# Re-planning of PSUM banks for the state read, the second value tile, the normalised transpose and the second hidden layer in the software-pipelined attention and FFN kernel

A Trainium2 kernel in raw Bass, reviewed for correctness before it was run.

## The reference

~~~python
import numpy as np
import jax
import jax.numpy as jnp
def _softmax(x, axis=-1):
    return jax.nn.softmax(x, axis=axis)
def _gelu(x):
    return jax.nn.gelu(x, approximate=True)
def _silu(x):
    return jax.nn.silu(x)
def _sigmoid(x):
    return jax.nn.sigmoid(x)
def _layernorm(x, axis=-1, eps=1e-05):
    m = jnp.mean(x, axis=axis, keepdims=True)
    v = jnp.var(x, axis=axis, keepdims=True)
    return (x - m) / jnp.sqrt(v + eps)
def _scatter_add(tgt, idx, src, axis=0):
    return tgt.at[idx].add(src)
def _segment_sum(src, seg, n):
    return jax.ops.segment_sum(src, seg, n)
kernel_name = 'mk_xattn_ffn_d1_seqx_r4_3c2c3c'
def setup_inputs(seed: int=0):
    np.random.seed(seed)
    _w = jnp.asarray
    def _rec_inputs():
        import jax
        import jax.numpy as jnp
        _rk = jax.random.key(seed)
        x = -0.0002928 + 1 * jax.random.normal(jax.random.fold_in(_rk, 1), (16, 256, 256), jnp.float32)
        _lenS = 256 - jax.random.randint(jax.random.fold_in(_rk, 7), (16,), 0, max(1, 256 // 4) + 1, jnp.int32)
        _lenS2 = 256 - jax.random.randint(jax.random.fold_in(_rk, 8), (16,), 0, max(1, 256 // 4) + 1, jnp.int32)
        _ctx_1024P = jax.random.normal(jax.random.fold_in(_rk, 11), (16, 16, 256), jnp.float32)
        _ctx_1024c = jax.random.dirichlet(jax.random.fold_in(_rk, 511), 0.3 * jnp.ones((16,), jnp.float32), (16, 256))
        _ctx_1024t = jnp.einsum('bsk,bkd->bsd', _ctx_1024c, _ctx_1024P)
        _ctx_1024t = _ctx_1024t * jax.lax.rsqrt(jnp.mean(jnp.square(_ctx_1024t)) + 1e-12) * 0.953939
        ctx_1024 = -1.39393e-06 + 0.999914 * (_ctx_1024t + 0.3 * jax.random.normal(jax.random.fold_in(_rk, 611), (16, 256, 256), jnp.float32))
        return (x, ctx_1024)
    x, ctx_1024 = _rec_inputs()
    def _L0_xattn_setup():
        import jax, jax.numpy as jnp
        import numpy as np
        B, S, DIM, NH = (2, 512, 256, 8)
        DH = DIM // NH
        GATE_SOFT_CAP = 15.0
        BACKEND_EPS = 5e-05
        NORM_EPS = 1e-06
        def _mlstm_parallel(q, k, v, i_pre, f_pre):
            log_fg = jax.nn.log_sigmoid(f_pre)
            lf_cs = jnp.cumsum(log_fg, axis=-1)
            lf = jnp.concatenate([jnp.zeros_like(lf_cs[..., :1]), lf_cs], axis=-1)
            log_d = lf[..., 1:, None] - lf[..., None, 1:] + i_pre[..., None, :]
            t_idx = jnp.arange(q.shape[2])
            mask = t_idx[:, None] >= t_idx[None, :]
            log_d = jnp.where(mask, log_d, -jnp.inf)
            m = jnp.max(log_d, axis=-1, keepdims=True)
            d_mat = jnp.exp(log_d - m)
            scores = jnp.einsum('bhtd,bhsd->bhts', q, k) * (1.0 / np.sqrt(DH))
            s_mat = scores * d_mat
            denom = jnp.maximum(jnp.abs(jnp.sum(s_mat, axis=-1, keepdims=True)), jnp.exp(-m)) + BACKEND_EPS
            return jnp.einsum('bhts,bhsd->bhtd', s_mat, v) / denom
        key = jax.random.key(seed)
        kq, kk, kv, kw = jax.random.split(key, 4)
        q = jax.random.normal(kq, (B, S, DIM), dtype=jnp.float32)
        k = jax.random.normal(kk, (B, S, DIM), dtype=jnp.float32)
        v = jax.random.normal(kv, (B, S, DIM), dtype=jnp.float32)
        ifgate_w = 0.02 * jax.random.normal(kw, (2 * NH, 3 * DIM), dtype=jnp.float32)
        ifgate_b = jnp.concatenate([jnp.full((NH,), -10.0, dtype=jnp.float32), jnp.linspace(3.0, 6.0, NH, dtype=jnp.float32)])
        outnorm_w = jnp.zeros((DIM,), dtype=jnp.float32)
        return {'q': q, 'k': k, 'v': v, 'ifgate_w': ifgate_w, 'ifgate_b': ifgate_b, 'outnorm_w': outnorm_w}
    _L0_xattn_all = _L0_xattn_setup()
    _L0_xattn_in = {k: v for k, v in _L0_xattn_all.items() if k in ('ifgate_w', 'ifgate_b', 'outnorm_w')}
    del _L0_xattn_all
    def _L0_ffn_setup():
        import jax, jax.numpy as jnp
        import numpy as np
        D_IN, D_HID = (256, 1024)
        def _ternary(key, shape):
            return jax.random.randint(key, shape, -1, 2).astype(jnp.float32)
        def _tlin(x, w, s):
            return jnp.einsum('bsi,oi->bso', x, w) * s
        key = jax.random.key(seed)
        ks = jax.random.split(key, 12)
        inv = lambda fan: 1.0 / np.sqrt(fan).astype(np.float32)
        return {'x': jax.random.normal(ks[0], (4, 512, D_IN), dtype=jnp.float32), 'w1_w': _ternary(ks[1], (D_HID, D_IN)), 'w1_s': jax.random.uniform(ks[2], (D_HID,), dtype=jnp.float32) * inv(D_IN), 'w2_w': _ternary(ks[3], (D_HID, D_IN)), 'w2_s': jax.random.uniform(ks[4], (D_HID,), dtype=jnp.float32) * inv(D_IN), 'h1_w': _ternary(ks[5], (D_HID, D_HID)), 'h1_s': jax.random.uniform(ks[6], (D_HID,), dtype=jnp.float32) * inv(D_HID), 'h2_w': _ternary(ks[7], (D_HID, D_HID)), 'h2_s': jax.random.uniform(ks[8], (D_HID,), dtype=jnp.float32) * inv(D_HID), 'w3_w': _ternary(ks[9], (D_IN, D_HID)), 'w3_s': jax.random.uniform(ks[10], (D_IN,), dtype=jnp.float32) * inv(D_HID)}
    _L0_ffn_all = _L0_ffn_setup()
    _L0_ffn_in = {k: v for k, v in _L0_ffn_all.items() if k in ('w1_w', 'w1_s', 'w2_w', 'w2_s', 'h1_w', 'h1_s', 'h2_w', 'h2_s', 'w3_w', 'w3_s')}
    del _L0_ffn_all
    return {'x': x, 'ctx_1024': ctx_1024, 'L0_xattn_ifgate_w': _L0_xattn_in['ifgate_w'], 'L0_xattn_ifgate_b': _L0_xattn_in['ifgate_b'], 'L0_xattn_outnorm_w': _L0_xattn_in['outnorm_w'], 'L0_ffn_w1_w': _L0_ffn_in['w1_w'], 'L0_ffn_w1_s': _L0_ffn_in['w1_s'], 'L0_ffn_w2_w': _L0_ffn_in['w2_w'], 'L0_ffn_w2_s': _L0_ffn_in['w2_s'], 'L0_ffn_h1_w': _L0_ffn_in['h1_w'], 'L0_ffn_h1_s': _L0_ffn_in['h1_s'], 'L0_ffn_h2_w': _L0_ffn_in['h2_w'], 'L0_ffn_h2_s': _L0_ffn_in['h2_s'], 'L0_ffn_w3_w': _L0_ffn_in['w3_w'], 'L0_ffn_w3_s': _L0_ffn_in['w3_s']}
def reference(x, ctx_1024, L0_xattn_ifgate_w, L0_xattn_ifgate_b, L0_xattn_outnorm_w, L0_ffn_w1_w, L0_ffn_w1_s, L0_ffn_w2_w, L0_ffn_w2_s, L0_ffn_h1_w, L0_ffn_h1_s, L0_ffn_h2_w, L0_ffn_h2_s, L0_ffn_w3_w, L0_ffn_w3_s):
    import jax
    import jax.numpy as jnp
    def _L0_xattn_ref(q, k, v, ifgate_w, ifgate_b, outnorm_w):
        import jax, jax.numpy as jnp
        import numpy as np
        B, S, DIM, NH = (2, 512, 256, 8)
        DH = DIM // NH
        GATE_SOFT_CAP = 15.0
        BACKEND_EPS = 5e-05
        NORM_EPS = 1e-06
        def _mlstm_parallel(q, k, v, i_pre, f_pre):
            log_fg = jax.nn.log_sigmoid(f_pre)
            lf_cs = jnp.cumsum(log_fg, axis=-1)
            lf = jnp.concatenate([jnp.zeros_like(lf_cs[..., :1]), lf_cs], axis=-1)
            log_d = lf[..., 1:, None] - lf[..., None, 1:] + i_pre[..., None, :]
            t_idx = jnp.arange(q.shape[2])
            mask = t_idx[:, None] >= t_idx[None, :]
            log_d = jnp.where(mask, log_d, -jnp.inf)
            m = jnp.max(log_d, axis=-1, keepdims=True)
            d_mat = jnp.exp(log_d - m)
            scores = jnp.einsum('bhtd,bhsd->bhts', q, k) * (1.0 / np.sqrt(DH))
            s_mat = scores * d_mat
            denom = jnp.maximum(jnp.abs(jnp.sum(s_mat, axis=-1, keepdims=True)), jnp.exp(-m)) + BACKEND_EPS
            return jnp.einsum('bhts,bhsd->bhtd', s_mat, v) / denom
        b, s, dim = q.shape
        gate_in = jnp.concatenate([q, k, v], axis=-1)
        pre = gate_in @ ifgate_w.T + ifgate_b
        pre = GATE_SOFT_CAP * jnp.tanh(pre / GATE_SOFT_CAP)
        i_pre = pre[..., :NH].transpose(0, 2, 1)
        f_pre = pre[..., NH:].transpose(0, 2, 1)
        qh = q.reshape(b, s, NH, DH).transpose(0, 2, 1, 3)
        kh = k.reshape(b, s, NH, DH).transpose(0, 2, 1, 3)
        vh = v.reshape(b, s, NH, DH).transpose(0, 2, 1, 3)
        h = _mlstm_parallel(qh, kh, vh, i_pre, f_pre)
        rrms = jax.lax.rsqrt(jnp.mean(h * h, axis=-1, keepdims=True) + NORM_EPS)
        gain = (1.0 + outnorm_w).reshape(1, NH, 1, DH)
        h = h * rrms * gain
        return h.transpose(0, 2, 1, 3).reshape(b, s, dim)
    def _L0_ffn_ref(x, w1_w, w1_s, w2_w, w2_s, h1_w, h1_s, h2_w, h2_s, w3_w, w3_s):
        import jax, jax.numpy as jnp
        import numpy as np
        D_IN, D_HID = (256, 1024)
        def _ternary(key, shape):
            return jax.random.randint(key, shape, -1, 2).astype(jnp.float32)
        def _tlin(x, w, s):
            return jnp.einsum('bsi,oi->bso', x, w) * s
        h = jax.nn.silu(_tlin(x, w1_w, w1_s)) * _tlin(x, w2_w, w2_s)
        h = jax.nn.gelu(_tlin(h, h1_w, h1_s), approximate=False)
        h = jax.nn.gelu(_tlin(h, h2_w, h2_s), approximate=False)
        return _tlin(h, w3_w, w3_s)
    x = x + _L0_xattn_ref(_layernorm(x, axis=-1), ctx_1024, ctx_1024, L0_xattn_ifgate_w, L0_xattn_ifgate_b, L0_xattn_outnorm_w)
    x = x + _L0_ffn_ref(_layernorm(x, axis=-1), L0_ffn_w1_w, L0_ffn_w1_s, L0_ffn_w2_w, L0_ffn_w2_s, L0_ffn_h1_w, L0_ffn_h1_s, L0_ffn_h2_w, L0_ffn_h2_s, L0_ffn_w3_w, L0_ffn_w3_s)
    return x
_drawn_inputs = setup_inputs
def setup_inputs(seed=0):
    import zlib
    import numpy as np
    out = dict(_drawn_inputs(seed))
    spreads = {'L0_xattn_outnorm_w': (0.0, 0.1)}
    factors = {}
    for name, (base, spread) in spreads.items():
        noise = np.random.default_rng([zlib.crc32(name.encode()), seed]).standard_normal(out[name].shape)
        drawn = base * np.exp(spread * noise) if base else spread * noise
        out[name] = jnp.asarray(drawn.astype(out[name].dtype))
    for name, factor in factors.items():
        out[name] = (out[name] * factor).astype(out[name].dtype)
    return out
~~~

## The kernel before

This version passed the check below.

Parts that the change does not touch are left out, as marked.

~~~python
from contextlib import ExitStack
import numpy as np
import concourse.bass as bass
from concourse import mybir
ALU = mybir.AluOpType
ACT = mybir.ActivationFunctionType
AX = mybir.AxisListType
F32 = mybir.dt.float32
F32R = mybir.dt.float32r
BF16 = mybir.dt.bfloat16
I32 = mybir.dt.int32
P = 128
BATCH, SEQ, DIM = 16, 256, 256
HEADS, DH = 8, 32
HID = 1024
TILES = SEQ // P
CH = DIM // P
KH = HID // P
ROWGRP = P // DH
DV = DH + 1
STRIP = 32
STRIPS = P // STRIP
CAP = 15.0
SCORE_SCALE = float(1.0 / np.sqrt(DH))
BACKEND_EPS, RMS_EPS, LN_EPS = 5e-05, 1e-06, 1e-05
MASKED = 1e30
RSQRT_SEED = 0x5F3759DF
W = 2
PAIRS = BATCH // W
NT = W * SEQ
Q = W * TILES
BH = W * HEADS
UNIT = 1024
# ... lines 34 to 38 left out
UNITS = UNIT_W3 + KH * DIM // UNIT
COLS = UNITS * UNIT
LOADS = ((0, 2), (0, 2), (1, 2), (1, 2), (1, 1), (1, 3), (2, 4), (2, 4), (3, 2))
LAYERS = 4
GELU = 4
STAGE = 4
RAW = 4
ROW_G, ROW_FLOOR, ROW_CHUNK = 0, 32, 64
ROWS = ROW_CHUNK + BH
GATE_COLS = ROW_FLOOR + BH
ROW_LOW = 64
SPLIT_COLS = ROW_LOW + GATE_COLS
SPLIT_WIDTH = SPLIT_COLS + HEADS
COMPARED_BEFORE_LAST = 6
RSQRT_STEPS = 11
NORM_STEPS = 3 + RSQRT_STEPS
MIX_STEPS = 8 + RSQRT_STEPS + 1
GATE_STEPS = 3
SCAN_STEPS = 6
RESIDUAL_STEPS = 3
MASK_STEPS = W * CH
EXP_STEPS = W * CH
SMAT_STEPS = W * ROWGRP
def build(nc, x, ctx_tok, ctx_t, gate_w, gate_b, outnorm_w, w_cols, scales, w3_s, out):
    with ExitStack() as stack:
        def sb(name, shape, dt=F32):
            return stack.enter_context(nc.sbuf_tensor(name, shape, dt))
        def sem(name):
            return stack.enter_context(nc.semaphore(name))
        x1_kept = nc.dram_tensor("x1_kept", [PAIRS, P, Q, DIM], F32, kind="Internal").ap()
        m_rows = nc.dram_tensor("m_rows", [BH, SEQ], F32, kind="Internal").ap()
# ... lines 70 to 118 left out
        ps_f = stack.enter_context(nc.psum_tensor("ps_f", [P, 4, NT], F32))
        ps_a = stack.enter_context(nc.psum_tensor("ps_a", [P, 4, NT], F32))
# ... lines 121 to 227 left out
        s_tail_out = [sem(f"s_tail_out{n}") for n in range(Q - 1)]
        def first(j):
            return isinstance(j, int) and j == 0
        def zT(j):
            return work[:, 0:CH] if first(j) else zT_buf[:]
        def ctxT(j):
            return work[:, CH:2 * CH] if first(j) else ctxT_buf[:]
        def plain(j):
            return j < W
        gate_low = decay[0:GATE_COLS, Q * DIM:Q * DIM + SEQ]
# ... lines 238 to 242 left out
        FIRST_WEIGHED = (2, 3, 0, 1)
        gained = work[:, CH:2 * CH].rearrange("p c n -> p (c n)")
        mixed = z[:].rearrange("p q d -> p (q d)")
        keys_part = zT_buf[0:GATE_COLS, 0, 0:SEQ]
        CENTRED = (2, 3)
        def gate_of(j):
            return ps_a[:, 3, 0:SEQ] if isinstance(j, int) and j == 1 else gate_out
        def x1_first(q):
            return ps_f[:, q, 0:DIM]
        def x_landed(j):
            return s_xin[j % 2], 16 * (j // 2 + j % 2)
        def spread_out(h):
            return ps_f[:, h // 2, h % 2 * SEQ:(h % 2 + 1) * SEQ]
        def score_out(j, b, rowgrp):
            return ps_f[:, rowgrp] if first(j) and b else ps_a[:, rowgrp]
        def value_out(j, b, t):
            if first(j):
                return (ps_f if b else ps_a)[:, 2 + t, 0:HEADS * DV]
            return ps_a[:, 2 + b, 0:HEADS * DV]
        def resident(i):
            return xs[i % 2] if isinstance(i, int) else xs[0]
        def turn_of(i):
            return 2 * i % 4 if isinstance(i, int) else 0
        def reuse(eng, semaphore, value):
            if not (isinstance(value, int) and value <= 0):
                eng.wait_ge(semaphore, value)
        def score_tiles(b):
            return decay[:, b * HEADS * SEQ:(b + 1) * HEADS * SEQ].rearrange("p (c r n) -> p c r n", c=CH, r=ROWGRP)
        def decay_of(b, h, t):
            at = ((b * HEADS + h) * TILES + t) * P
            return decay[:, at:at + P]
        ORDER = [u for n in range(N_W1) for u in (UNIT_W1 + n, UNIT_W2 + n)] + list(range(UNIT_H1, UNITS))
        PER_SLOT = [len(range(n, UNITS, STAGE)) for n in range(STAGE)]
        def weights_in(eng, layer):
            eng.wait_ge(s_wgt[layer], 16 * sum(n == layer for n, _ in LOADS))
        def unit_landed(i, u):
            q = ORDER.index(u)
# ... lines 280 to 293 left out
        def _(sp):
            def load_z(j):
                sp.wait_ge(s_zT, j)
                sp.dma_start(z[:], x[j]).then_inc(s_zin, 16)
            def load_ctxT(j):
# ... lines 299 to 350 left out
            load_v(0)
            sp.dma_start(gain_b[:], outnorm_w.to_broadcast([P, DIM])).then_inc(s_gain, 16)
            sp.dma_start(scl[:], scales).then_inc(s_scl, 16)
            keep_rows(1)
# ... lines 355 to 408 left out
        def _(pool):
# ... lines 410 to 416 left out
            def place_gate_weights():
# ... lines 418 to 420 left out
                src = gw_in.rearrange("p c (k g) -> p c k g", k=2)
                pool.tensor_copy(dst[:, 0:CH], src[:, 0:CH]).then_inc(s_gw_plain, 1)
                pool.tensor_tensor(dst[:, CH:2 * CH], src[:, CH:2 * CH], src[:, 2 * CH:3 * CH], ALU.add).then_inc(s_gw_plain, 1)
            def split_gate_weights():
                pool.memset(gw_split[:].bitcast(F32), 0.0).then_inc(s_gw_clear, 1)
                pool.tensor_copy(gw[:, 0:CH], gw_in[:, 0:CH]).then_inc(s_gw_whole, 1)
                pool.tensor_tensor(gw[:, CH:2 * CH], gw_in[:, CH:2 * CH], gw_in[:, 2 * CH:3 * CH], ALU.add).then_inc(s_gw_whole, 1)
                pool.wait_ge(s_gw_whole, 2)
                pool.wait_ge(s_gw_clear, 1)
                for k, r0 in enumerate((ROW_G, ROW_FLOOR)):
                    at = slice(HEADS + r0, 2 * HEADS + r0)
                    pool.tensor_copy(gw_split[:, :, at], gw[:, :, k * HEADS:(k + 1) * HEADS]).then_inc(s_gw_split, 1)
                pool.wait_ge(s_gw_split, 2)
                for k, r0 in enumerate((ROW_G, ROW_FLOOR)):
# ... lines 435 to 446 left out
            def first_gain():
# ... lines 448 to 450 left out
                for q, ready in enumerate((s_near_first, s_num_first, s_near, s_num)):
# ... lines 452 to 455 left out
                    dst = gained.rearrange("p (q h d) -> p q h d", q=Q, h=HEADS)[:, q]
                    pool.tensor_tensor(dst, src, gain, ALU.mult).then_inc(s_gained, 1)
            def split_keys_low(j):
                pool.wait_ge(s_keys_hi, j - W + 1)
                pool.tensor_tensor(keys_lo, ctxT(j), keys_hi.bitcast(F32), ALU.subtract).then_inc(s_keys_lo, 1)
            def split_normed_low(j):
                pool.wait_ge(s_zhi, j - W + 1)
                pool.tensor_tensor(normed_lo, zT(j), normed_hi.bitcast(F32), ALU.subtract).then_inc(s_zlo, 1)
            pool.memset(ident[:], 0.0).then_inc(s_ident, 1)
            pool.memset(head_mask[:], SCORE_SCALE).then_inc(s_ident, 1)
# ... lines 466 to 473 left out
            pool.affine_select(out=head_mask[:], in_=head_mask[:], compare_op=ALU.is_ge, fill=0.0, base=0,
                               pattern=[[0, CH], [-DH, ROWGRP], [0, DV]], channel_multiplier=1).then_inc(s_ident, 1)
            pool.wait_ge(s_ident, 7)
            pool.affine_select(out=head_mask[:], in_=head_mask[:], compare_op=ALU.is_ge, fill=0.0, base=DH - 1,
                               pattern=[[0, CH], [DH, ROWGRP], [0, DV]], channel_multiplier=-1).then_inc(s_ident, 1)
            place_gate_weights()
            pool.wait_ge(s_ident, 6)
# ... lines 481 to 486 left out
            pool.wait_ge(s_gain, 16)
            pool.tensor_scalar(gain_b[:], gain_b[:], 1.0, None, ALU.add).then_inc(s_gain, 1)
            first_gain()
            load_weights((5, 6, 7, 8))
# ... lines 491 to 494 left out
                if g < PAIRS:
                    split_keys_low(g)
                    split_normed_low(g)
            def general_path(i):
                pool.sem_inc(s_alone, 1)
            if_general(pool, general_path)
        @block.scalar
        def _(act):
            def split_keys(j):
                act.wait_ge(s_ctxT[j % 2], 16 * (j // 2) + 16)
                reuse(act, s_gate, j)
                if j >= 2:
                    act.wait_ge(s_mm, 2 * KH * (j - 2) + KH)
                act.activation(keys_hi, ctxT(j), ACT.Copy).then_inc(s_keys_hi, 1)
            def take_zT(j):
                source = ps_a[:, 0:CH]
                if first(j):
                    act.wait_ge(s_zT_first, 1)
                    act.activation(zT(j)[:, 0], source[:, 0], ACT.Copy).then_inc(s_zTe_first, 1)
                    act.wait_ge(s_zT, 1)
                    act.activation(zT(j)[:, 1], source[:, 1], ACT.Copy).then_inc(s_zTe, 1)
                    return
                act.wait_ge(s_zT, j + 1)
                act.activation(zT(j), source, ACT.Copy).then_inc(s_zTe, 1)
                if plain(j):
                    return
                reuse(act, s_gate, j)
                if j >= 2:
                    act.wait_ge(s_mm, 2 * KH * (j - 2) + KH)
                act.activation(normed_hi, source, ACT.Copy).then_inc(s_zhi, 1)
            def take_gate_low(j):
                act.wait_ge(s_gate, j + 1)
                act.activation(gate_low, gate_out[ROW_LOW:SPLIT_COLS], ACT.Copy).then_inc(s_gate_low, 1)
            def soft_cap(j):
                if plain(j):
                    act.wait_ge(s_gate, j + 1)
                else:
                    act.wait_ge(s_gate_sum, j - W + 1)
                act.activation(rows[0:GATE_COLS], gate_of(j)[0:GATE_COLS] if plain(j) else gate_sum, ACT.Tanh, bias=gb[:], scale=1.0 / CAP).then_inc(s_gact, 1)
            def softplus(j):
                act.preload_act_table_set("natural_log_exp_and_others")
                act.wait_ge(s_gact, GATE_STEPS * j + 1)
                if j >= 2:
                    act.wait_ge(s_num, j)
                if j == 1:
                    act.wait_ge(s_num, 1)
                act.activation(f_row, rows[ROW_FLOOR:GATE_COLS], ACT.Exp, scale=-CAP).then_inc(s_gact, 1)
                act.wait_ge(s_gact, GATE_STEPS * j + 2)
# ... lines 543 to 559 left out
            def first_decays(c):
                act.wait_ge(s_mask, 2 * c + 2)
                part = decay[:, c * ROWGRP * SEQ:(c + 1) * ROWGRP * SEQ]
                act.activation(part, part, ACT.Exp, scale=-1.0).then_inc(s_exp, 1)
            def masked_decays(bank):
                act.wait_ge(s_spread, HEADS // 2 + bank + 1)
                for h in (2 * bank, 2 * bank + 1):
                    for t in range(TILES):
# ... lines 568 to 572 left out
            def first_near(b, done):
# ... lines 574 to 576 left out
                squares = h_sq.rearrange("p (b t h d) -> p b t h d", b=W, t=TILES, h=HEADS)[:, b, 0]
                act.activation(squares, near.rearrange("p (h e) -> p h e", e=DV)[:, :, 0:DH], ACT.Square).then_inc(s_square, 1)
            def first_num_square():
                act.wait_ge(s_num, 1)
                squares = h_sq.rearrange("p (b t h d) -> p b t h d", b=W, t=TILES, h=HEADS)[:, :, 1]
                both = heads.rearrange("p (b t h) e -> p b t h e", b=W, t=TILES)[:, :, 1, :, 0:DH]
                act.activation(squares, both, ACT.Square).then_inc(s_square, 1)
            def take_near(j):
                dst = num[:].rearrange("p (b t e) -> p b t e", b=W, t=TILES)[:, :, 0]
                act.wait_ge(s_pv, Q * j + W)
                act.activation(dst, ps_a[:, 2:4, 0:HEADS * DV], ACT.Copy).then_inc(s_near, 1)
            def root(n, logs, v, y):
                act.wait_ge(s_var, n + 1)
# ... lines 590 to 604 left out
            def take_z2T(j):
                if first(j):
                    act.wait_ge(s_z2T_first, 1)
                    act.activation(z2_hi[:, 0], ps_a[:, 0], ACT.Copy).then_inc(s_z2hi_first, 1)
                    act.wait_ge(s_z2T, 1)
                    act.activation(z2_hi[:, 1], ps_a[:, 1], ACT.Copy).then_inc(s_z2hi, 1)
                    return
                act.wait_ge(s_z2T, j + 1)
                act.activation(z2_hi, ps_a[:, 0:CH], ACT.Copy).then_inc(s_z2hi, 1)
            def silu(i, m):
                bank = (turn_of(i) + 2 * m) % 4
                act.wait_ge(s_ab, KH * i + m + 1)
                act.activation(work[:, m % 2], ps_f[:, bank], ACT.Silu, scale=scl[:, 0, m:m + 1]).then_inc(s_silu, 1)
            def hi_1(i, m):
                act.wait_ge(s_hf, KH * i + m + 1)
                act.activation(h_hi[0][:, m], work[:, 2 + m % 2], ACT.Copy).then_inc(s_hi1, 1)
            def gelu(i, layer, m):
                n = 2 * KH * i + KH * layer + m
                act.wait_ge(s_mm, n + 1)
                if layer == 0 and m < GELU:
                    act.wait_ge(s_lo1, KH * i + KH)
                else:
                    act.wait_ge(s_lo, n - GELU + 1)
                act.activation(work[:, m % GELU], ps_f[:, (turn_of(i) + m) % 4], ACT.Gelu,
                               scale=scl[:, 2 + layer, m:m + 1]).then_inc(s_gelu, 1)
                act.wait_ge(s_gelu, n + 1)
                if layer == 1 and m == 4 and isinstance(i, int) and i + 2 < PAIRS:
                    act.wait_ge(s_gate, i + 3)
                act.activation(h_hi[1 - layer][:, m], work[:, m % GELU], ACT.Copy).then_inc(s_hi, 1)
            def batch(i, a_stage, g_stage):
                j, g = i + 1, i + 2
                for m in range(KH):
                    silu(i, m)
                    if m >= 1:
                        hi_1(i, m - 1)
                    if first(i) and m == 3:
                        take_cols(1)
                hi_1(i, KH - 1)
                if a_stage:
# ... lines 644 to 704 left out
        def _(dve):
# ... lines 706 to 769 left out
            def norm_1_apply(j):
                if plain(j):
                    dve.wait_ge(s_zT, j)
                norm_apply(j, xs[j] if plain(j) else z, z, s_z)
            def norm_2_stats(j, src):
# ... lines 775 to 777 left out
            def add_gate_low(j):
                dve.wait_ge(s_gate_low, j - W + 1)
                dve.tensor_tensor(gate_sum, gate_out[0:GATE_COLS], gate_low, ALU.add).then_inc(s_gate_sum, 1)
            def scan_f(j):
                dve.wait_ge(s_gact, GATE_STEPS * j + GATE_STEPS)
                n = SCAN_STEPS * j
                f = f_row
                dve.tensor_tensor_scan(f, f, f, 0.0, ALU.add, ALU.max).then_inc(s_scan, 1)
            def shift_g(j):
                n = SCAN_STEPS * j
                f = f_row
                dve.wait_ge(s_scan, n + 1)
                g = rows[ROW_G:ROW_G + BH]
                dve.scalar_tensor_tensor(g, g, CAP, f, ALU.mult, ALU.add).then_inc(s_scan, 1)
                dve.wait_ge(s_scan, n + 2)
            def scan_m(j):
# ... lines 794 to 802 left out
            def offsets(j):
# ... lines 804 to 807 left out
                dve.tensor_scalar(rows[ROW_CHUNK:ROWS, 0:P], g[:, 0:P], c, None, ALU.subtract).then_inc(s_scan, 1)
                dve.tensor_scalar(rows[ROW_CHUNK:ROWS, P:SEQ], m[:, P:SEQ], -1.0, c, ALU.mult, ALU.add).then_inc(s_scan, 1)
            def first_masks():
                dve.wait_ge(s_cols, 1)
# ... lines 812 to 837 left out
            def weigh_scores(j, b):
                for r in FIRST_WEIGHED if first(j) else range(ROWGRP):
                    dve.wait_ge(s_qk, W * j + b + 1)
                    dve.wait_ge(s_exp, EXP_STEPS * j + CH * (b + 1))
                    s = score_tiles(b)[:, :, r]
                    dve.scalar_tensor_tensor(s, score_out(j, b, r).rearrange("p (c n) -> p c n", c=CH), SCORE_SCALE, s, ALU.mult, ALU.mult)\
                       .then_inc(s_smat, 1)
            def take_state(j):
                dve.wait_ge(s_st, j + 1)
                mask = head_mask[:].rearrange("p c h d -> p (c h d)").rearrange("p (o n) -> p o n", o=1)\
                    .to_broadcast([P, W, HEADS * DV])
                dve.tensor_tensor(state[:].rearrange("p (b n) -> p b n", b=W), ps_a[:, 0:W, 0:HEADS * DV], mask, ALU.mult)\
                   .then_inc(s_state, 1)
            def take_far(j):
                dve.wait_ge(s_farmm, j + 1)
                far = state[:].rearrange("p (b h d) -> p b h d", b=W, d=DV)
                u = e_cols[:, 1, 1, :].rearrange("p (b h o) -> p b h o", b=W, o=1).to_broadcast([P, W, HEADS, DV])
                dve.tensor_tensor(far, ps_a[:, 0:W, 0:HEADS * DV].rearrange("p b (h d) -> p b h d", d=DV), u, ALU.mult)\
                   .then_inc(s_far, 1)
            def take_num(j):
                dve.wait_ge(s_far, j + 1)
                dve.wait_ge(s_pv, Q * j + Q)
                dst = num[:].rearrange("p (b t e) -> p b t e", b=W, t=TILES)[:, :, 1]
                dve.tensor_tensor(dst, ps_a[:, 2:4, 0:HEADS * DV], state[:].rearrange("p (b n) -> p b n", b=W), ALU.add)\
                   .then_inc(s_num, 1)
            def first_num(b):
                if b == 0:
                    dve.wait_ge(s_gw_split, 4)
                dve.wait_ge(s_far, 1)
                dve.wait_ge(s_pv, TILES * (b + 1))
                dst = num[:].rearrange("p (b t e) -> p b t e", b=W, t=TILES)[:, b, 1]
                far = state[:].rearrange("p (b n) -> p b n", b=W)[:, b]
                dve.tensor_tensor(dst, value_out(0, b, 1), far, ALU.add).then_inc(s_num if b else s_num_first, 1)
                dve.wait_ge(s_num if b else s_num_first, 1)
            def first_reduce(t):
                dve.wait_ge(s_square, W + t)
                squares = h_sq.rearrange("p (b t h d) -> p b t h d", b=W, t=TILES, h=HEADS)[:, :, t]
                sums = rms[:, 2].rearrange("p (b t h) -> p b t h", b=W, t=TILES)[:, :, t]
                link(s_lead, 0, dve.tensor_reduce(sums, squares, AX.X, ALU.add))
            def first_residual():
                dve.wait_ge(s_zT, 2)
                for q in range(Q):
                    at = slice(q * HEADS, (q + 1) * HEADS)
# ... lines 881 to 884 left out
            def keep_first_x1(half):
                dve.wait_ge(s_mixed, Q)
                dve.wait_ge(s_x1, Q)
                at = slice(half * TILES, (half + 1) * TILES)
                dve.tensor_tensor(xs[0][:, at], z[:, at], xs[0][:, at], ALU.add).then_inc(s_resid, 1 + half)
            def first_norm_2_stats():
                for q in range(Q):
# ... lines 892 to 896 left out
                link(s_lead, 0, last)
                dve.tensor_scalar(nw[:, 0, 0:Q], mv[:, :, 1], LN_EPS, None, ALU.add).then_inc(s_var, 1)
                dve.tensor_scalar(minus_mean[:], mv[:, :, 0], -1.0, None, ALU.mult).then_inc(s_mean, 1)
            def first_norm_2_apply():
# ... lines 901 to 905 left out
            def first_divide():
                total = heads[:, :, DH]
                dve.wait_ge(s_near, 1)
                dve.wait_ge(s_floor, 1)
                link(s_lead, 0, dve.scalar_tensor_tensor(den[:, 0], total, -1.0, total, ALU.mult, ALU.max))
                dve.scalar_tensor_tensor(den[:, 0], den[:, 0], BACKEND_EPS,
                                         floor[:].rearrange("p b t h -> p (b t h)"), ALU.add, ALU.max).then_inc(s_floored, 1)
                dve.wait_ge(s_floored, 1)
                link(s_lead, 0, dve.reciprocal(den[:, 1], den[:, 0]))
            def first_mix():
                link(s_lead, 0, dve.tensor_tensor(rms[:, 2], rms[:, 2], den[:, 1], ALU.mult))
                link(s_lead, 0, dve.scalar_tensor_tensor(rms[:, 2], rms[:, 2], 1.0 / DH, den[:, 1], ALU.mult, ALU.mult))
                dve.tensor_scalar(rms[:, 0], rms[:, 2], RMS_EPS, None, ALU.add).then_inc(s_var, 1)
                dve.wait_ge(s_root, 2)
                newton(rms, Q * HEADS)
                link(s_lead, 0, dve.tensor_tensor(den[:, 0], rms[:, 3], den[:, 1], ALU.mult))
            def mix_divide(j):
                count[s_mix] = 0
                base = MIX_STEPS * (j - 1)
                total = heads[:, :, DH]
                dve.wait_ge(s_near, j + 1)
                dve.wait_ge(s_num, j + 1)
                dve.wait_ge(s_floor, j + 1)
                link(s_mix, base, dve.scalar_tensor_tensor(den[:, 0], total, -1.0, total, ALU.mult, ALU.max))
# ... lines 930 to 1090 left out
            dve.memset(rows[:], 0.0).then_inc(s_cleared, 1)
            dve.memset(state[:, 0:2 * SEQ], 0.0).then_inc(s_cleared, 1)
            first_norm_stats(xs[0])
            first_norm_apply(0, xs[0], z, s_z_first)
# ... lines 1095 to 1130 left out
                norm_rsqrt(s_norm2, g)
                norm_2_apply(g, xs[0])
                take_z2T(g)
                batch(g, False, False)
            if_general(dve, general_path)
        @block.tensor
        def _(pe):
            def turn(src, to, done):
                for c in range(CH):
                    for q in range(Q):
                        last = pe.transpose(to[:, c, q * P:(q + 1) * P], src[:, q, c * P:(c + 1) * P], ident[:])
                last.then_inc(done, 1)
            def turn_z(j):
                pe.wait_ge(s_z, j)
                if j >= 2:
                    pe.wait_ge(s_num, j)
                else:
                    pe.wait_ge(s_far, j)
                turn(z, ps_a[:, 0:CH], s_zT)
            def turn_first(src, ready, half_done, done):
                for q in range(Q):
                    pe.wait_ge(ready, q + 1)
                    for c in range(CH):
                        last = pe.transpose(ps_a[:, c, q * P:(q + 1) * P], src[:, q, c * P:(c + 1) * P], ident[:])
                        if q == Q - 1:
                            last.then_inc(done if c else half_done, 1)
            def turn_z2(j):
                pe.wait_ge(s_z2, j)
                if isinstance(j, int) and 0 < j < PAIRS - 1:
                    pe.wait_ge(s_zhi, j)
                turn(z2, ps_a[:, 0:CH], s_z2T)
            def plain_gates(j, source, base):
                to = gate_of(j)[0:GATE_COLS]
                for c in range(CH):
# ... lines 1165 to 1184 left out
            def plain_gates_normed(j):
                if not first(j):
                    pe.wait_ge(s_zTe, j + 1)
                plain_gates(j, zT(j), 0).then_inc(s_gate, 1)
            def add_keys_part():
                pe.wait_ge(s_keys_kept, 1)
                pe.wait_ge(s_num_first, 1)
                pe.matmul(gate_of(1)[0:GATE_COLS], ident[0:GATE_COLS, 0:GATE_COLS], keys_part, start=True, stop=False)
            def first_x1_kept():
                pe.wait_ge(s_square, W)
                pe.wait_ge(s_num, 1)
                for q in range(Q):
                    pe.matmul(x1_first(q), ident[:], xs[0][:, q], start=True, stop=False)
# ... lines 1198 to 1210 left out
                            last.then_inc(s_z2T if c else s_z2T_first, 1)
            def spread_maxima(b, h0):
                for h in (h0, h0 + 1):
                    row = b * HEADS + h
                    last = pe.matmul(spread_out(h), ident[:, row:row + 1].to_broadcast([P, P]), state[:, SEQ:2 * SEQ],
                                     start=True, stop=b == 0)
                    if b:
                        later = future_half.rearrange("p (o n) -> p o n", o=1).to_broadcast([P, TILES, P])
                        last = pe.matmul(spread_out(h).rearrange("p (o n) -> p o n", o=TILES), ident_half, later,
                                         start=False, stop=True)
                last.then_inc(s_spread, 1)
            def gates(j):
                pe.wait_ge(s_gw_split, 4)
                pe.wait_ge(s_keys_lo, j - W + 1)
                pe.wait_ge(s_zTe, j + 1)
                pe.wait_ge(s_num, j)
                to = gate_out[0:SPLIT_COLS]
                for b in range(W):
                    at = slice(HEADS * (1 - b), HEADS * (1 - b) + SPLIT_COLS)
                    for c in range(CH):
                        for part in (keys_hi, keys_lo):
                            pe.matmul(to, gw_split[:, CH + c, at], part[:, c, b * SEQ:(b + 1) * SEQ],
                                      start=(b == 0 and c == 0 and part is keys_hi), stop=False)
                pe.wait_ge(s_zlo, j - W + 1)
                for b in range(W):
                    at = slice(HEADS * (1 - b), HEADS * (1 - b) + SPLIT_COLS)
                    for c in range(CH):
                        for part in (normed_hi, normed_lo):
                            last = pe.matmul(to, gw_split[:, c, at], part[:, c, b * SEQ:(b + 1) * SEQ], start=False,
                                             stop=(b == W - 1 and c == CH - 1 and part is normed_lo))
                last.then_inc(s_gate, 1)
# ... lines 1242 to 1246 left out
            def scores(j, b):
# ... lines 1248 to 1254 left out
                else:
                    pe.wait_ge(s_smat, SMAT_STEPS * j + ROWGRP)
                for t in range(TILES):
                    for c in range(CH):
# ... lines 1259 to 1264 left out
            def make_state(j):
                pe.wait_ge(s_kwt, j + 1)
                pe.wait_ge(s_smat, SMAT_STEPS * j + (ROWGRP if first(j) else SMAT_STEPS))
                for b in range(W):
                    for h in range(HEADS):
# ... lines 1270 to 1276 left out
                    last = pe.matmul(value_out(j, b, t)[strip, h * DV:(h + 1) * DV], decay_of(b, h, t)[:, strip],
                                     v_aug[:, b * TILES + t, h, :], start=True, stop=True)
                return last
            def first_values(b, part):
                pe.wait_ge(s_smat, ROWGRP * b + 2 * part + 2)
                for r in FIRST_WEIGHED[2 * part:2 * part + 2]:
                    for h in (r, r + ROWGRP):
                        for t in range(TILES):
                            if (b, part) == (0, 1):
                                last = pe.matmul(value_out(0, b, t)[:, h * DV:(h + 1) * DV], decay_of(b, h, t),
                                                 v_aug[:, b * TILES + t, h, :], start=True, stop=True)
                            else:
                                last = values_of_head(0, b, h, t)
                last.then_inc(s_pv, 1)
            def values(j, t, b):
                if t == 1:
                    pe.wait_ge(s_near, j + 1)
                for h in range(HEADS):
                    last = values_of_head(j, b, h, t)
                last.then_inc(s_pv, 1)
            def read_state(j):
                pe.wait_ge(s_state, j + 1)
                for b in range(W):
                    at = slice((b * TILES + 1) * P, (b * TILES + 2) * P)
                    for c in range(CH):
                        n = ROWGRP * DV
                        last = pe.matmul(ps_a[:, b, c * n:(c + 1) * n], zT(j)[:, c, at],
                                         state[:, (b * CH + c) * n:(b * CH + c + 1) * n], start=True, stop=True)
                last.then_inc(s_farmm, 1)
            def columns(u, col, width, as_is):
                if as_is:
                    slot = ORDER.index(u) % STAGE
                    return stage[:, slot * UNIT + col:slot * UNIT + col + width]
                return wgt[:, u * UNIT + col:u * UNIT + col + width]
            def moving(a, as_is):
                return a.bitcast(F32) if as_is else a
            def swiglu(i, m, as_is):
                bank = (turn_of(i) + 2 * m) % 4
                if m == 1:
                    reuse(pe, s_ysc, W * i)
                if m >= 2:
                    pe.wait_ge(s_hf, KH * i + m - 1)
# ... lines 1319 to 1323 left out
                        w = columns(base + m // per, (m % per * CH + c) * P, P, as_is)
                        pe.matmul(ps_f[:, bank + half], w, moving(z2_hi[:, c], as_is), start=(c == 0), stop=False)
                        last = pe.matmul(ps_f[:, bank + half], w, moving(z2_lo[:, c], as_is), start=False, stop=(c == CH - 1))
                last.then_inc(s_ab, 1)
            def first_swiglu():
                for part, landed in ((z2_hi, (s_z2hi_first, s_z2hi)), (z2_lo, (s_z2lo_first, s_z2lo))):
                    for c in range(CH):
                        pe.wait_ge(landed[c], 1)
                        for half, base in enumerate((UNIT_W1, UNIT_W2)):
                            last = pe.matmul(ps_f[:, half], columns(base, c * P, P, False), part[:, c],
                                             start=(part is z2_hi and c == 0), stop=(part is z2_lo and c == CH - 1))
                last.then_inc(s_ab, 1)
            def hidden(i, layer, m, ks, as_is):
                group = KH * layer + m
                unit = UNIT_H1 + group
                bank = (turn_of(i) + m) % 4
                if ks[0] == 0:
                    if as_is:
                        pe.wait_ge(*unit_landed(i - PAIRS, unit))
                    if group < 4:
                        pe.wait_ge(s_hf, KH * i + 7 + group // 2)
                    else:
                        pe.wait_ge(s_gelu, 2 * KH * i + group - 3)
                for k in ks:
                    if m < 2:
                        if layer == 0:
                            pe.wait_ge(s_lo1, KH * i + k + 1)
                        else:
                            pe.wait_ge(s_lo, 2 * KH * i + k + 1)
                    w = columns(unit, k * P, P, as_is)
                    pe.matmul(ps_f[:, bank], w, moving(h_hi[layer][:, k], as_is), start=(k == 0), stop=False)
                    last = pe.matmul(ps_f[:, bank], w, moving(h_lo[layer][:, k], as_is), start=False, stop=(k == KH - 1))
                if ks[-1] == KH - 1:
                    last.then_inc(s_mm, 1)
            def hidden_layer(i, layer, as_is, between, within, after):
                for k in range(KH - 1):
                    for m in range(2):
                        hidden(i, layer, m, (k,), as_is)
# ... lines 1362 to 1370 left out
            def count_inexact():
                pe.wait_ge(s_inexact_sum, 1)
                pe.matmul(ps_a[0:1, 0, 0:1], inexact_sum[:], ones[:], start=True, stop=True).then_inc(s_inexact_all, 1)
            def project(i, as_is, final):
                per = UNIT // DIM
# ... lines 1376 to 1403 left out
            def batch(i, a_stage, g_stage, as_is=False, last=False):
# ... lines 1405 to 1422 left out
                        make_state(j)
                        values(j, 0, 0)
                        values(j, 0, 1)
                def after_3(m):
                    if g_stage and m == 2:
                        gates(g)
                    if a_stage and m == 7:
                        turn_z2(j)
                    if g_stage and m == 7:
                        turn_rows(g)
                def within_2(m):
                    if a_stage and m == 7:
                        read_state(j)
                        values(j, 1, 0)
                        values(j, 1, 1)
                def between_2(k):
                    pass
                def between_3(k):
                    if g_stage and k == 3:
                        turn_z(g)
                def within_3(m):
                    pass
                weights_in(pe, 1)
                hidden_layer(i, 0, as_is, between_2, within_2, after_2)
                weights_in(pe, 2)
                hidden_layer(i, 1, as_is, between_3, within_3, after_3)
                weights_in(pe, 3)
                project(i, as_is, last)
            def keep_clock(products, bank):
                for _ in range(products):
                    pe.matmul(bank[:, 0:P], ident[:], ident[:], start=True, stop=True)
            def keep_clock_wide(products, bank):
                moving_in = ident[:].rearrange("p (o n) -> p o n", o=1).to_broadcast([P, NT // P, P])
                for _ in range(products):
                    pe.matmul(bank.rearrange("p (o n) -> p o n", o=NT // P), ident[:], moving_in, start=True, stop=True)
# ... lines 1458 to 1473 left out
            for bank in range(HEADS // 2):
                pe.wait_ge(s_mask, bank + 1)
                spread_maxima(1, 2 * bank)
                if bank == 1:
# ... lines 1478 to 1501 left out
def kernel(x, ctx_1024, L0_xattn_ifgate_w, L0_xattn_ifgate_b, L0_xattn_outnorm_w, L0_ffn_w1_w, L0_ffn_w1_s, L0_ffn_w2_w,
# ... lines 1503 to 1534 left out
    args = {n: nc.dram_tensor(n, a.shape, F32, kind="ExternalInput").ap() for n, a in arrays.items()}
    out = nc.dram_tensor("out", (PAIRS, P, Q, DIM), F32, kind="ExternalOutput").ap()
# ... lines 1537 to 1540 left out
~~~

## The change

The change removes stalls in the attention stage that is woven into the FFN matmuls. For every pair after the first, the second tile's value products move to banks 0 and 1 of `ps_a`. They then need not wait for `take_near`, and from the third pair on the transposed normalised input goes to banks 2 and 3. The state read for batch element 0 borrows a bank of `ps_f` that layer 0 has finished with, and batch element 1 uses spare columns of `ps_a`. Layer 1 visits its banks in the order 0, 1, 3, 2 so that the borrowed bank is claimed last, and `turn_z` moves forward into layer 0.

~~~diff
--- before.py
+++ after.py
@@ -257,9 +257,17 @@
             return ps_f[:, rowgrp] if first(j) and b else ps_a[:, rowgrp]
         def value_out(j, b, t):
             if first(j):
                 return (ps_f if b else ps_a)[:, 2 + t, 0:HEADS * DV]
-            return ps_a[:, 2 + b, 0:HEADS * DV]
+            return ps_a[:, b if t else 2 + b, 0:HEADS * DV]
+        def zT_out(j):
+            return ps_a[:, 0:CH] if plain(j) else ps_a[:, 2:2 + CH]
+        FAR = CH * ROWGRP * DV
+        FAR_PART = ROWGRP * DV
+        def far_bank(j):
+            return (turn_of(j - 1) + 2) % 4
+        def hidden_bank(i, layer, m):
+            return (turn_of(i) + ((0, 1, 3, 2) if layer else (0, 1, 2, 3))[m % 4]) % 4
         def resident(i):
             return xs[i % 2] if isinstance(i, int) else xs[0]
         def turn_of(i):
             return 2 * i % 4 if isinstance(i, int) else 0
@@ -506,9 +514,9 @@
                 if j >= 2:
                     act.wait_ge(s_mm, 2 * KH * (j - 2) + KH)
                 act.activation(keys_hi, ctxT(j), ACT.Copy).then_inc(s_keys_hi, 1)
             def take_zT(j):
-                source = ps_a[:, 0:CH]
+                source = zT_out(j)
                 if first(j):
                     act.wait_ge(s_zT_first, 1)
                     act.activation(zT(j)[:, 0], source[:, 0], ACT.Copy).then_inc(s_zTe_first, 1)
                     act.wait_ge(s_zT, 1)
@@ -624,9 +632,9 @@
                 if layer == 0 and m < GELU:
                     act.wait_ge(s_lo1, KH * i + KH)
                 else:
                     act.wait_ge(s_lo, n - GELU + 1)
-                act.activation(work[:, m % GELU], ps_f[:, (turn_of(i) + m) % 4], ACT.Gelu,
+                act.activation(work[:, m % GELU], ps_f[:, hidden_bank(i, layer, m)], ACT.Gelu,
                                scale=scl[:, 2 + layer, m:m + 1]).then_inc(s_gelu, 1)
                 act.wait_ge(s_gelu, n + 1)
                 if layer == 1 and m == 4 and isinstance(i, int) and i + 2 < PAIRS:
                     act.wait_ge(s_gate, i + 3)
@@ -849,17 +857,25 @@
                 dve.tensor_tensor(state[:].rearrange("p (b n) -> p b n", b=W), ps_a[:, 0:W, 0:HEADS * DV], mask, ALU.mult)\
                    .then_inc(s_state, 1)
             def take_far(j):
                 dve.wait_ge(s_farmm, j + 1)
+                if not first(j):
+                    far = state[:].rearrange("p (b h d) -> p b h d", b=W, d=DV)
+                    u = e_cols[:, 1, 1, :].rearrange("p (b h o) -> p b h o", b=W, o=1).to_broadcast([P, W, HEADS, DV])
+                    dve.tensor_tensor(far[:, 0], ps_f[:, far_bank(j), 0:FAR].rearrange("p (h d) -> p h d", d=DV), u[:, 0], ALU.mult)
+                    parts = ps_a[:, 0:CH, FAR:FAR + FAR_PART].rearrange("p c (h d) -> p c h d", d=DV)
+                    dve.tensor_tensor(far[:, 1].rearrange("p (c h) d -> p c h d", c=CH), parts,
+                                      u[:, 1].rearrange("p (c h) d -> p c h d", c=CH), ALU.mult).then_inc(s_far, 1)
+                    return
                 far = state[:].rearrange("p (b h d) -> p b h d", b=W, d=DV)
                 u = e_cols[:, 1, 1, :].rearrange("p (b h o) -> p b h o", b=W, o=1).to_broadcast([P, W, HEADS, DV])
                 dve.tensor_tensor(far, ps_a[:, 0:W, 0:HEADS * DV].rearrange("p b (h d) -> p b h d", d=DV), u, ALU.mult)\
                    .then_inc(s_far, 1)
             def take_num(j):
                 dve.wait_ge(s_far, j + 1)
                 dve.wait_ge(s_pv, Q * j + Q)
                 dst = num[:].rearrange("p (b t e) -> p b t e", b=W, t=TILES)[:, :, 1]
-                dve.tensor_tensor(dst, ps_a[:, 2:4, 0:HEADS * DV], state[:].rearrange("p (b n) -> p b n", b=W), ALU.add)\
+                dve.tensor_tensor(dst, ps_a[:, 0:W, 0:HEADS * DV], state[:].rearrange("p (b n) -> p b n", b=W), ALU.add)\
                    .then_inc(s_num, 1)
             def first_num(b):
                 if b == 0:
                     dve.wait_ge(s_gw_split, 4)
@@ -1142,12 +1158,12 @@
                 last.then_inc(done, 1)
             def turn_z(j):
                 pe.wait_ge(s_z, j)
                 if j >= 2:
-                    pe.wait_ge(s_num, j)
+                    pe.wait_ge(s_near, j)
                 else:
                     pe.wait_ge(s_far, j)
-                turn(z, ps_a[:, 0:CH], s_zT)
+                turn(z, zT_out(j), s_zT)
             def turn_first(src, ready, half_done, done):
                 for q in range(Q):
                     pe.wait_ge(ready, q + 1)
                     for c in range(CH):
@@ -1222,9 +1238,9 @@
             def gates(j):
                 pe.wait_ge(s_gw_split, 4)
                 pe.wait_ge(s_keys_lo, j - W + 1)
                 pe.wait_ge(s_zTe, j + 1)
-                pe.wait_ge(s_num, j)
+                pe.wait_ge(s_zhi, j - W + 1)
                 to = gate_out[0:SPLIT_COLS]
                 for b in range(W):
                     at = slice(HEADS * (1 - b), HEADS * (1 - b) + SPLIT_COLS)
                     for c in range(CH):
@@ -1288,20 +1304,26 @@
                             else:
                                 last = values_of_head(0, b, h, t)
                 last.then_inc(s_pv, 1)
             def values(j, t, b):
-                if t == 1:
-                    pe.wait_ge(s_near, j + 1)
                 for h in range(HEADS):
                     last = values_of_head(j, b, h, t)
                 last.then_inc(s_pv, 1)
             def read_state(j):
                 pe.wait_ge(s_state, j + 1)
+                if not first(j):
+                    pe.wait_ge(s_gelu, 2 * KH * (j - 1) + 7)
                 for b in range(W):
                     at = slice((b * TILES + 1) * P, (b * TILES + 2) * P)
                     for c in range(CH):
                         n = ROWGRP * DV
-                        last = pe.matmul(ps_a[:, b, c * n:(c + 1) * n], zT(j)[:, c, at],
+                        if first(j):
+                            to = ps_a[:, b, c * n:(c + 1) * n]
+                        elif b == 0:
+                            to = ps_f[:, far_bank(j), c * n:(c + 1) * n]
+                        else:
+                            to = ps_a[:, c, FAR:FAR + n]
+                        last = pe.matmul(to, zT(j)[:, c, at],
                                          state[:, (b * CH + c) * n:(b * CH + c + 1) * n], start=True, stop=True)
                 last.then_inc(s_farmm, 1)
             def columns(u, col, width, as_is):
                 if as_is:
@@ -1335,16 +1357,18 @@
                 last.then_inc(s_ab, 1)
             def hidden(i, layer, m, ks, as_is):
                 group = KH * layer + m
                 unit = UNIT_H1 + group
-                bank = (turn_of(i) + m) % 4
+                bank = hidden_bank(i, layer, m)
                 if ks[0] == 0:
                     if as_is:
                         pe.wait_ge(*unit_landed(i - PAIRS, unit))
                     if group < 4:
                         pe.wait_ge(s_hf, KH * i + 7 + group // 2)
                     else:
-                        pe.wait_ge(s_gelu, 2 * KH * i + group - 3)
+                        pe.wait_ge(s_gelu, 2 * KH * i + (group - 2 if layer == 1 and m == 2 else group - 3))
+                    if layer == 1 and m == 3 and isinstance(i, int) and i + 1 < PAIRS:
+                        pe.wait_ge(s_far, i + 2)
                 for k in ks:
                     if m < 2:
                         if layer == 0:
                             pe.wait_ge(s_lo1, KH * i + k + 1)
@@ -1434,13 +1458,14 @@
                     if a_stage and m == 7:
                         read_state(j)
                         values(j, 1, 0)
                         values(j, 1, 1)
+                    if g_stage and m == 7:
+                        turn_z(g)
                 def between_2(k):
                     pass
                 def between_3(k):
-                    if g_stage and k == 3:
-                        turn_z(g)
+                    pass
                 def within_3(m):
                     pass
                 weights_in(pe, 1)
                 hidden_layer(i, 0, as_is, between_2, within_2, after_2)
~~~

## The check

The check is the build for the chip, then a run in the instruction-level simulator with its race detector on. The run must end, and the outputs must be finite and agree with the reference within bounds. The ways it can end:

A. it passes
B. a data race: two accesses to the same memory (SBUF, PSUM or DRAM) that nothing orders, a PSUM bank conflict among them
C. a semaphore race: a wait that different increments can meet, or an increment or clear that is not ordered with a wait and can change what the wait sees
D. deadlock or hang: instructions wait on each other for ever, whether the build finds the cycle, the simulator stops, or the run times out
E. NaN or inf turns up in an output or on the way
F. wrong values: finite, but they differ from the reference by more than the check allows
G. a read of memory that was never written or still holds another tile's data, or an access out of bounds
H. the build refuses the kernel: no space, an operand or instruction that the hardware rules do not allow, or a check of the builder such as low-precision accumulation
I. the chip stops the program with an error

## The review, before the run

The riskiest area is the new placement of far and value products for j ≥ 1.

**`ps_f` loan.** `far_bank(j)` is `turn_of(i) + 2` with i = j − 1, the bank layer 0 used for m = 6. `pe.wait_ge(s_gelu, 2 * KH * (j - 1) + 7)` covers gelu n = 6. Group 7, left open around `within_2(7)`, lies in relative bank 3. Layer 1 takes bank 2 only at m = 3, behind `s_gelu` ≥ 8 and `pe.wait_ge(s_far, i + 2)`. Safe.

**Layer 1 order.** The group at m = 2 now lands in bank 3, last used by n = 7. Its wait becomes `group - 2` = 8, which is right. Groups 14 and 15 wait for 11 and 12, which are n = 10 and n = 11 in the same permuted banks. `gelu` and `hidden` share `hidden_bank`. Banks 0 and 1 keep their places, so the later `s_ysc` reuse is unaffected.

**Banks 2 and 3 of `ps_a`.** `turn_z(g)` waits for `s_near` ≥ g, so `take_near(j)` has finished reading. `gates(g)` waits for `s_zTe` and `s_zhi`, so both ACT reads of the transpose are done. `zT_buf` is overwritten only after `s_zT`, which follows `read_state(j)` in PE order. Safe.

**Banks 0 and 1 of `ps_a`.** `read_state` waits for `s_state`, so `take_state` has finished. `take_num` waits for `s_pv` and `s_far`. `turn_z2(j)` follows through `s_z2`. These are safe.

One pair remains. `read_state(j)` puts batch element 1 in `ps_a[:, c, FAR:FAR + n]`, columns 264 to 395 of banks 0 and 1, and increments `s_farmm`. PE then runs `values(j, 1, 0)` and `values(j, 1, 1)`, which write `ps_a[:, b, 0:264]`, the same two banks.

Meanwhile DVE, released by `s_farmm`, reads `parts = ps_a[:, 0:CH, FAR:FAR + FAR_PART]` on all 128 partitions. `values` has lost its only wait and never waits for `s_far`. `take_far` waits only for `s_farmm`, which fires before the value products. Nothing orders the PE writes against this DVE read.

The columns are disjoint, but the Trainium skill's page "PSUM — Partial Sum Buffer" says that two engines on one bank and 32-partition quadrant collide even at different columns. The previous version kept take_far in banks 0 and 1 and these values in banks 2 and 3.

The overlap is wide. Each `values` call issues products for eight heads in strips, dozens of small matmuls. The first `take_far` operation covers 264 elements of `ps_f`, only a few hundred nanoseconds, before the second reads the contested banks. This pattern first occurs at j = 1 and recurs for every later pair. It deserves the least trust; a wait for `s_far` ≥ j + 1 before the second-tile products would close it.

**Written bits.** A `start=True` value product clears bits, not far data, and no open accumulation group shares those banks. Values survive.

**Deadlock.** PE now waits for `s_z` ≥ g before group 7 of layer 0 completes. If DVE placed `norm_1_apply(g)` after the low part of n = 7, this would hang. That order is not shown. The input can be loaded as soon as the preceding transpose is done, so an earlier place is likely. Where `g_stage` holds, the `s_far` wait at m = 3 follows `gates`, which formerly required the even later `s_num`.

**Shapes and numerics.** 264 + 132 = 396 fits a 512-column bank. Splitting `u` and `far` by `(c h)` matches `(b * CH + c) * n`. Each tensor_tensor has one PSUM input. The arithmetic is unchanged. `s_far` sits on the second DVE operation, and in-order execution covers the first.

A 15%, B 67%, C 2%, D 9%, E 1%, F 3%, G 1%, H 1%, I 1%

Forecast: B

## The result

The version failed with a data race.

~~~text
PsumBankConflict: PSUM bank conflict (core 0): DVE READ(ps_a) and the earlier PE WRITE(ps_a) both use PSUM bank 4, partitions 0-31, and nothing orders them: the earlier instruction is PE instruction #576 and engine DVE is only synchronized with PE instructions through #563. Two engines may not access one 2048-byte PSUM bank within the same 32-partition quadrant at the same time, reads included and whether or not their bytes overlap (here partitions 0-31 on PE and 0-127 on DVE): the bank is one single-ported RAM per partition and the hardware does not arbitrate. On trn2 the NEFF runs to completion and NRT reports TRAINIUM_NC_ERROR_TYPE_PSUM_COLLISION (NRT_EXEC_COMPLETED_WITH_ERR, code 1004), a colliding read can return corrupted data and a colliding Activation or DVE write is mostly dropped; measured for every pairing of a PE write, an Activation read or write and a DVE read or write in one block, clean across quadrants and across banks. Order the two with a semaphore wait, or put them on different banks. (neuron-cc's scheduler fences such pairs, in a pass concourse does not run; Tile serializes the accesses to each PSUM bank.)
Prior Instruction I-5262 :  PE Matmult out=[dt.float32@ps_a_set+99:[[2048, 32], [1, 33]]] in=[dt.float32@v_aug_set+363:[[1056, 128], [1, 33]], dt.float32@decay_set+896:[[4096, 128], [1, 32]]] start_tensor_calc=True stop_tensor_calc=True tile_size=(128, 32) tile_position=(0, 0) 
Current Instruction I-2358 : DVE TensorTensor out=[dt.float32@state_set+264:[[528, 128], [1, 264]]] in=[dt.float32@ps_a_set+264:[[2048, 128], [512, 2], [1, 132]], dt.float32@e_cols_set+56:[[64, 128], [1, 8], [0, 33]]] op=AluOpType.mult  update:S[s_far]++1
~~~

## The repair

A later version passed the same check. Against the failing version:

~~~diff
--- before.py
+++ after.py
@@ -856,18 +856,19 @@
                     .to_broadcast([P, W, HEADS * DV])
                 dve.tensor_tensor(state[:].rearrange("p (b n) -> p b n", b=W), ps_a[:, 0:W, 0:HEADS * DV], mask, ALU.mult)\
                    .then_inc(s_state, 1)
             def take_far(j):
                 dve.wait_ge(s_farmm, j + 1)
                 if not first(j):
                     far = state[:].rearrange("p (b h d) -> p b h d", b=W, d=DV)
                     u = e_cols[:, 1, 1, :].rearrange("p (b h o) -> p b h o", b=W, o=1).to_broadcast([P, W, HEADS, DV])
                     dve.tensor_tensor(far[:, 0], ps_f[:, far_bank(j), 0:FAR].rearrange("p (h d) -> p h d", d=DV), u[:, 0], ALU.mult)
+                    dve.wait_ge(s_pv, Q * j + Q)
                     parts = ps_a[:, 0:CH, FAR:FAR + FAR_PART].rearrange("p c (h d) -> p c h d", d=DV)
                     dve.tensor_tensor(far[:, 1].rearrange("p (c h) d -> p c h d", c=CH), parts,
                                       u[:, 1].rearrange("p (c h) d -> p c h d", c=CH), ALU.mult).then_inc(s_far, 1)
                     return
                 far = state[:].rearrange("p (b h d) -> p b h d", b=W, d=DV)
                 u = e_cols[:, 1, 1, :].rearrange("p (b h o) -> p b h o", b=W, o=1).to_broadcast([P, W, HEADS, DV])
                 dve.tensor_tensor(far, ps_a[:, 0:W, 0:HEADS * DV].rearrange("p b (h d) -> p b h d", d=DV), u, ALU.mult)\
                    .then_inc(s_far, 1)
             def take_num(j):
~~~

## Why

**The cause.** Three placements put two engines on one pair of banks. In `read_state`, batch element 1 of the state read goes to `to = ps_a[:, c, FAR:FAR + n]`, columns 264 to 395 of banks 0 and 1 of `ps_a`. In `value_out`, `return ps_a[:, b if t else 2 + b, 0:HEADS * DV]` sends the second-tile value products to columns 0 to 263 of the same two banks. In `take_far`, DVE reads `parts = ps_a[:, 0:CH, FAR:FAR + FAR_PART]` from both banks on all 128 partitions.

PE code order in `within_2(7)` is `read_state(j)`, `values(j, 1, 0)`, `values(j, 1, 1)`. The last matmul of `read_state` increments `s_farmm`, and that is all `take_far` waits for. PE runs on into the value products with no wait, so those writes and the DVE read are unordered.

**Decoding the message.** The DVE operand `ps_a_set+264` with `[512, 2], [1, 132]` is `parts`, and the instruction carries `s_far`, so it is the second operation of `take_far`.

The PE operand `decay_set+896` is 7 × 128. In `decay_of`, (b × 8 + h) × 2 + t = 7 gives b = 0, h = 3, t = 1. `v_aug_set+363` is (1 × 8 + 3) × 33, and `ps_a_set+99` is 3 × 33, which agree. The instruction is head 3, first 32-partition strip, in `values(j, 1, 0)`. The output in bank 0 of `ps_a` rules out j = 0, because `value_out` uses other banks there.

The synchronisation count fits too. With four strips per head, twelve matmuls cover heads 0 to 2, and head 3's first strip is the thirteenth. 563 + 13 = 576, so #563 fits the last matmul of `read_state`. That reading rests on four products per head, since part of `values_of_head` is left out.

The earlier version kept the two apart by bank: `take_far` read banks 0 and 1 while the value products wrote banks 2 and 3. The removed `s_near` wait is not the cause. It ordered PE behind ACT's `take_near`, and keeping it would not have ordered PE against `take_far`.

**The repair.** One line does it: `dve.wait_ge(s_pv, Q * j + Q)` between the two DVE operations. Each pair adds four increments to `s_pv`, and the fourth comes from the last matmul of `values(j, 1, 1)`. DVE therefore reads the two banks after PE has finished these value products.

The far data are still intact, because the value products write other columns and their `start=True` clears written-bits, not data. On the far side, `turn_z2(j)` is the next visible PE write to these banks, and it waits for `s_z2`.

No cycle arises. PE does not wait for this pair's `s_far` before the value products. Its later wait, `pe.wait_ge(s_far, i + 2)` at m = 3 of layer 1, stands after them in PE order.

This is a cure, since it supplies the missing order. The first operation, which reads `ps_f`, stays before the wait and can still overlap the value products. The opposite order, PE waiting for `s_far` before the second-tile products, should also remove the conflict; not run.

**Not involved.** The repair leaves `zT_out`, the earlier `turn_z`, `hidden_bank`, the `group - 2` wait, the `ps_f` loan and the `s_zhi` wait as they were, and the check passes.

**Open.** The message does not say which pair it met. Whether the failing version would also have given wrong values in the simulator is not shown.

## On a chip

Yes, it can do harm: PE writing while VectorE reads one bank and quadrant raises `PSUM_COLLISION`, the run completes with status 1004, and the read of `parts` can return wrong data that goes on into `state` and `num`. This rests on the tool message and on the Trainium skill's page "PSUM — Partial Sum Buffer", which reports such collisions measured on trn2 at disjoint columns as well; this kernel was not run on a chip.

## The review in hindsight

The review was right in both letter and place. The deciding step was to list PE's instructions after the `s_farmm` increment and ask what held them back: "Nothing orders the PE writes against this DVE read." It then judged the pair by bank and not by column, which kept the disjoint ranges 0 to 263 and 264 to 395 from looking safe.

One remark is true but easy to misread. "`values` has lost its only wait" need not mean that the removed `s_near` wait mattered here. That wait concerned ACT's `take_near` and would not have ordered PE against `take_far`; the bank moves alone make the fault.

Its proposed fix holds PE until `s_far`. The shown repair holds DVE until `s_pv` instead, so PE need not wait for DVE before the value products. The 9% on deadlock came from lines that are left out, and the repaired version ran to its end with the same `turn_z` placement.

## What to carry to other kernels

When a result moves into spare columns of a PSUM bank, list every engine that touches that bank in the same 32-partition quadrants and find a semaphore for each pair; disjoint columns do not count as separation. A semaphore raised at the end of one PE step orders the reader behind that step and the PE work before it, not against later PE work, so look at what PE issues next into the same bank. When a buffer changes bank, repeat the check for waits that were unnecessary only because the banks used to differ.
